# A change to a kernel

A Trainium2 kernel in raw Bass. Each change is traced through the code before it is run; then its result is given, and at the end why.

## The inputs

The reference program's inputs, by name, type and shape:

~~~text
L0_attn_x: float32 [2, 1024, 128]
L0_attn_w_down_q: float32 [64, 128]
L0_attn_w_down_kv: float32 [64, 128]
L0_attn_w_up_q: float32 [1024, 64]
L0_attn_w_up_k: float32 [1024, 64]
L0_attn_w_up_v: float32 [1024, 64]
L0_attn_w_out: float32 [128, 1024]
L0_attn_ln_scale: float32 [128]
L0_attn_ln_bias: float32 [128]
L0_ffn_gate_w: float32 [128, 8]
L0_ffn_gate_b: float32 [8]
L0_ffn_w1: float32 [8, 128, 512]
L0_ffn_b1: float32 [8, 512]
L0_ffn_w2: float32 [8, 512, 128]
L0_ffn_b2: float32 [8, 128]
L0_c: float32 [2, 128]
L0_wmod: float32 [128, 768]
~~~

## The kernel

This version passes the check below. Parts that the changes do not touch are left out, as marked.

~~~python
from contextlib import ExitStack
import numpy as np
import concourse.bass as bass
from concourse import mybir
ALU = mybir.AluOpType
ACT = mybir.ActivationFunctionType
AX = mybir.AxisListType
F32 = mybir.dt.float32
F32R = mybir.dt.float32r
I32 = mybir.dt.int32
P = 128
B, S, D = 2, 1024, 128
H, DH, LAT = 16, 64, 64
NT = B * S // P
TB = S // P
HP = H // 2
NPAIR = B * HP
HALF = 512
NSTEP = 2 * TB
E, F = 8, 512
NSL = 24
EPS = 1e-5
SCALE = 0.125
def ge(eng, sem, value):
    if not (isinstance(value, int) and value <= 0):
        eng.wait_ge(sem, value)
def ge_all(eng, *waits):
    for _, v in waits:
        if not isinstance(v, int):
            eng.compute_val(v)
    for sem, v in waits:
        ge(eng, sem, v)
def build(nc, t, out, dbg=None):
    ctx = ExitStack()
    with ctx:
        def sb(name, shape, dt=F32):
            return ctx.enter_context(nc.sbuf_tensor(name, shape, dt))
        def pb(name, shape=(P, HALF), dt=F32):
            return ctx.enter_context(nc.psum_tensor(name, list(shape), dt))
        def sem(name):
            return ctx.enter_context(nc.semaphore(name))
# ... lines 42 to 62 left out
        cos_sb = sb("cos_sb", [P, S])
        sin_sb = sb("sin_sb", [P, S])
        wqk = sb("wqk", [P, 2, P])
        us = sb("us", [P, 2, S])
        vs = sb("vs", [P, 2, S])
        xh = sb("xh", [P, 2, S], F32R)
# ... lines 69 to 82 left out
        rd_dram = nc.dram_tensor("rd_dram", [2, 2, HALF], F32, kind="Internal").ap()
        o_dram = nc.dram_tensor("o_dram", [NPAIR, P, S], F32, kind="Internal").ap()
# ... lines 85 to 115 left out
        xs_dram = nc.dram_tensor("xs_dram", [NSL * P, D], F32, kind="Internal").ap()
        ys_dram = nc.dram_tensor("ys_dram", [NSL * P, D], F32, kind="Internal").ap()
# ... lines 118 to 120 left out
        ps_x = pb("ps_x")
        names = ("init modps modsb silu crep bst mvr std rstd xn h0r hnx trp tre cps cev lps lev c "
                 "dve pool scores exp pv add maxps maxr nm u uev den denev rcp mul oev rope gps gev yps yev ytp ybk h2x h2tp h2te lgp lgx ex2 pre rtd cnt xwx sc ga xtp xte hps hev_a hev_d yo yoe fin"
                 ).split()
        s = {n: sem("s_" + n) for n in names}
        d_in, d_in2, d_in3 = sem("d_in"), sem("d_in2"), sem("d_in3")
        d_w = sem("d_w")
        d_cv = sem("d_cv")
        d_swap = [sem("d_swap0"), sem("d_swap1")]
        d_pq = [sem("d_pq0"), sem("d_pq1")]
        d_p2 = [sem("d_p20"), sem("d_p21")]
        d_m = [sem("d_m0"), sem("d_m1")]
        d_d1 = sem("d_d1")
# ... lines 134 to 143 left out
        def n_score(p, st, h):
            return 32 * p + 2 * st + h + 1
        def n_add(p, st, h):
            half, kt = divmod(st, TB)
            return 28 * p + 14 * half + 2 * (max(kt, 1) - 1) + h + 1
        def step_before(p, st, n):
            st -= n
            if st < 0:
                p, st = p - 1, st + NSTEP
            return None if isinstance(p, int) and p < 0 else (p, st)
        def pairs(eng, body):
            body(0, 0)
            with eng.Fori(1, NPAIR - 3, 2) as p:
                body(p, 1)
                body(p + 1, 0)
            for q in range(NPAIR - 3, NPAIR):
                body(q, q % 2)
        def last(p):
            return isinstance(p, int) and p >= NPAIR - 1
        def last2(p):
            return isinstance(p, int) and p >= NPAIR - 2
        MAXN = [0, 0, 0, 0, 3, 3, 3, 3, 4, 3, 3, 3, 3, 4, 0, 0]
        @block.tensor
        def _(pe):
            pe.wait_ge(s["crep"], 1)
            pe.wait_ge(d_in3, 80)
            for b in range(B):
                for n in range(2):
                    nc.tensor.matmul(ps_s[2 * b + n][:, 0:3 * D], c_rep[:, b, :], wmod_sb[:, n * 3 * D:(n + 1) * 3 * D],
                                     start=True, stop=True).then_inc(s["modps"], 1)
            pe.wait_ge(d_vo, 32)
            for n in range(2):
                for j in range(4):
                    for h in range(2):
# ... lines 178 to 189 left out
            for g in range(4):
                pe.wait_ge(s["tre"], g + 1)
                nc.tensor.matmul(ps_s[g][:], wd_sb[:], hT[:, g * HALF:(g + 1) * HALF],
                                 start=True, stop=True).then_inc(s["cps"], 1)
            pe.wait_ge(s["gev"], 2)
            for g in range(2):
                for n in range(8):
                    k = 8 * g + n
                    ins = nc.tensor.matmul(ps_m[g][:, n * LAT:(n + 1) * LAT], hT[:, k * P:(k + 1) * P],
                                           wd_sb[:, LAT:2 * LAT], start=True, stop=True)
                ins.then_inc(s["lps"], 1)
            def up(q, j):
                h, half = divmod(j, 2)
                if j == 0:
                    ge(pe, s["denev"], 2 * q - 3)
                ge(pe, s["uev"], 4 * q + j)
                if j == 0:
                    pe.wait_ge(d_w, 64 * (q + 1))
                nc.tensor.matmul(ps_x[:], wqk[:, h, :], cT[:, bass.ds((q // HP) * S + half * HALF, HALF)],
                                 start=True, stop=True).then_inc(s["u"], 1)
            def maxima(q, par, n):
                h, r = divmod(n, 16)
                qt, kh = divmod(r, 2)
                if r == 0:
                    pe.wait_ge(d_pq[h], 64 * (q + 1))
                ge(pe, s["maxr"], 32 * q + n - 1)
                qs = qq[:, par, h, :].rearrange("p (m t) -> p t m", t=TB)
                nc.tensor.matmul(ps_m[n % 2][:], qs[:, qt, :], kk[:, par, h, kh * HALF:(kh + 1) * HALF],
                                 start=True, stop=True).then_inc(s["maxps"], 1)
            def score(p, par, st, h):
                half, kt = divmod(st, TB)
                if st == 0:
                    pe.wait_ge(d_p2[h], 32 * (p + 1))
                before = step_before(p, st, 2)
                if before:
                    ge(pe, s["exp"], n_score(*before, h))
                bank = ps_s[2 * (st % 2) + h]
                nc.tensor.matmul(bank[:], kk[:, par, h, kt * P:(kt + 1) * P], qq[:, par, h, half * HALF:(half + 1) * HALF],
                                 start=True, stop=False)
                if st == 0:
                    pe.wait_ge(d_m[h], 16 * (p + 1))
                nc.tensor.matmul(bank[:], k2[0:65, par, h, kt * P:(kt + 1) * P], q2[0:65, par, h, half * HALF:(half + 1) * HALF],
                                 start=False, stop=True).then_inc(s["scores"], 1)
            def pv(p, par, st):
                half, kt = divmod(st, TB)
                if st == 0:
                    pe.wait_ge(d_cv, 16 * (p + 1))
                if kt == 0:
                    ge(pe, s["oev"], 2 * p + half)
                for h in range(2):
                    pe.wait_ge(s["exp"], n_score(p, st, h))
                    ins = nc.tensor.matmul(ps_o[64 * h:64 * h + 64, :], cv[:, par, kt, :], probs[:, st % 4, h, :],
                                           start=(kt == 0), stop=(kt == TB - 1))
                ins.then_inc(s["pv"], 1)
            def denominators(p, half):
                pe.wait_ge(s["add"], n_add(p, TB * half + TB - 1, 1))
                for h in range(2):
                    ins = nc.tensor.matmul(ps_x[32 * h:32 * h + 32, :], ones[:], acc[:, half, h, :], start=True, stop=True)
                ins.then_inc(s["den"], 1)
            for j in range(4):
                if j == 0:
                    pe.wait_ge(s["cev"], 4)
                up(0, j)
            for n in range(32):
                maxima(0, 0, n)
            for j in range(4):
                up(1, j)
            def pair(p, par):
                for st in range(NSTEP):
                    score(p, par, st, 0)
                    score(p, par, st, 1)
                    if not last(p):
                        for n in range(sum(MAXN[:st]), sum(MAXN[:st + 1])):
                            maxima(p + 1, 1 - par, n)
                    if st > 0:
                        pv(p, par, st - 1)
                    if st == 2 and not (isinstance(p, int) and p == 0):
                        pe.wait_ge(s["uev"], 4 * (p + 2) if not last(p) else 4 * NPAIR)
                        denominators(p - 1, 1)
                    if st == 10:
                        if isinstance(p, int) and p == 0:
                            pe.wait_ge(s["uev"], 8)
                        else:
                            pe.wait_ge(s["denev"], 2 * p)
                        denominators(p, 0)
                    if st in (11, 12, 13) and not last2(p):
                        up(p + 2, st - 11)
                if not last2(p):
                    up(p + 2, 3)
                pv(p, par, NSTEP - 1)
            pairs(pe, pair)
            pe.wait_ge(s["denev"], 2 * NPAIR - 1)
            denominators(NPAIR - 1, 1)
            def project(g):
                pe.wait_ge(d_on[g % 2], 16 * (g // 2 + 1))
                for j in range(HP):
                    ins = nc.tensor.matmul(ps_s[g % 2][:], g_all[:, j, :], on[g % 2][:, j, :],
                                           start=(j == 0), stop=(j == HP - 1))
                ins.then_inc(s["yps"], 1)
            def attn_back(g):
                pe.wait_ge(s["yev"], g + 1)
                if g >= 2:
                    pe.wait_ge(s["ybk"], g - 1)
                for n in range(4):
                    ins = nc.tensor.transpose(ps_s[2 + g % 2][:, n * P:(n + 1) * P], aT[:, g % 2, n * P:(n + 1) * P], ident[:])
                ins.then_inc(s["ytp"], 1)
            def logits(g):
# ... lines 297 to 307 left out
                ins.then_inc(s["lgp"], 1)
            pe.wait_ge(s["oev"], 2 * NPAIR)
            for g in range(5):
                if g < 4:
# ... lines 312 to 318 left out
            def slots_T(k, n):
                ge(pe, s["xte"], k - 1)
                nc.tensor.transpose(ps_m[n % 2][:, 0:P], xs[:, k, :], ident[:]).then_inc(s["xtp"], 1)
            pe.wait_ge(d_xs, 16)
            def up_e(k, n):
                pe.wait_ge(s["xte"], k + 1)
                pe.wait_ge(d_wp[n], 12 * (k - n) + 48)
                ge(pe, s["hev_a"], k - 1)
                ge(pe, s["hev_d"], k - 1)
                for c in range(4):
                    ins = nc.tensor.matmul(ps_s[n % 2 + (c & 2)][:, c * P:(c + 1) * P], w1_sb[n][:, c * P:(c + 1) * P], xT[n % 2],
                                           start=True, stop=True)
                ins.then_inc(s["hps"], 1)
            def down_e(k, n):
                pe.wait_ge(s["hev_a"], k + 1)
                pe.wait_ge(s["hev_d"], k + 1)
                ge(pe, s["yoe"], k - 1)
                for c in range(4):
                    ins = nc.tensor.matmul((ps_o, ps_x)[n % 2][:, 0:D], hid[n % 2][:, c * P:(c + 1) * P],
                                           w2_sb[n][:, c * P:(c + 1) * P], start=(c == 0), stop=(c == 3))
                ins.then_inc(s["yo"], 1)
# ... lines 340 to 346 left out
        def _(act):
            act.wait_ge(d_in, 16)
            nc.scalar.activation(c_e[:, 0, :], c_col[:], ACT.Exp, scale=-1.0).then_inc(s["silu"], 1)
            for n in range(4):
                act.wait_ge(s["modps"], n + 1)
                dst = mod[:, n // 2, 3 * (n % 2):3 * (n % 2) + 3, :].rearrange("p a d -> p (a d)")
                nc.scalar.copy(dst, ps_s[n][:, 0:3 * D]).then_inc(s["modsb"], 1)
            for n in range(2):
                act.wait_ge(s["gps"], n + 1)
                nc.scalar.copy(g_all[:, 4 * n:4 * n + 4, :].rearrange("p j d -> p (j d)"), ps_m[n][:]).then_inc(s["gev"], 1)
            for r in range(2):
                act.wait_ge(s["std"], r + 1)
                nc.scalar.activation(sd[:, 1, :], sd[:, 0, :], ACT.Sqrt).then_inc(s["rstd"], 1)
            act.wait_ge(d_in3, 80)
            for g in range(4):
                act.wait_ge(s["trp"], g + 1)
                nc.scalar.activation(hT[:, g * HALF:(g + 1) * HALF], ps_s[g % 4][:], ACT.Identity,
                                     bias=lns[:, 1:2], scale=lns[:, 0:1]).then_inc(s["tre"], 1)
            for g in range(4):
                act.wait_ge(s["cps"], g + 1)
                nc.scalar.copy(cT[:, g * HALF:(g + 1) * HALF], ps_s[g][:]).then_inc(s["cev"], 1)
            def up_out(q, j):
                h, half = divmod(j, 2)
                act.wait_ge(s["u"], 4 * q + j + 1)
                if half == 0:
                    ge(act, d_swap[h], 64 * q)
                    ge(act, s["rope"], 5 * (2 * q - 2 + h) + 5)
                nc.scalar.copy(us[:, h, half * HALF:(half + 1) * HALF], ps_x[:]).then_inc(s["uev"], 1)
            def expo(p, st, h):
                act.wait_ge(s["scores"], n_score(p, st, h))
                before = step_before(p, st, 4)
                if before:
                    bp, bst_ = before
                    if h == 0:
                        act.wait_ge(s["pv"], 16 * bp + bst_ + 1)
                    act.wait_ge(s["add"], n_add(bp, bst_, h))
                nc.scalar.activation(probs[:, st % 4, h, :], ps_s[2 * (st % 2) + h][:], ACT.Exp,
                                     scale=SCALE).then_inc(s["exp"], 1)
            def o_out(p, half):
                act.wait_ge(s["pv"], 16 * p + 8 * half + 8)
                ge(act, d_sp[half], 16 * p)
                nc.scalar.copy(ou[:, half, :], ps_o[:]).then_inc(s["oev"], 1)
            act.wait_ge(s["gps"], 2)
            for q in range(2):
                for j in range(4):
                    up_out(q, j)
            def pair(p, par):
                for st in range(NSTEP):
                    expo(p, st, 0)
                    expo(p, st, 1)
                    if st == 8:
                        o_out(p, 0)
                    if st in (12, 13, 14) and not last2(p):
                        up_out(p + 2, st - 12)
                if not last2(p):
                    up_out(p + 2, 3)
                o_out(p, 1)
            pairs(act, pair)
            for g in range(-1, 4):
                if g < 3:
                    n = g + 1
                    act.wait_ge(s["yps"], n + 1)
                    if n >= 2:
                        act.wait_ge(s["ytp"], n - 1)
                    nc.scalar.copy(aT[:, n % 2, :], ps_s[n % 2][:]).then_inc(s["yev"], 1)
                if g >= 0:
                    act.wait_ge(s["std"], 3 + g)
                    nc.scalar.activation(sd[:, 1, 4 * g:4 * g + 4], sd[:, 0, 4 * g:4 * g + 4], ACT.Sqrt).then_inc(s["rstd"], 1)
                    act.wait_ge(s["h2tp"], g + 1)
                    nc.scalar.copy(h2T[:, g * HALF:(g + 1) * HALF], ps_m[g % 2][:]).then_inc(s["h2te"], 1)
            act.wait_ge(s["lgx"], 1)
            nc.scalar.activation(rt[:, 1, :, :], rt[:, 0, :, :], ACT.Exp).then_inc(s["ex2"], 1)
            for k in range(NSL):
                n = k % 4
                act.wait_ge(s["xtp"], k + 1)
                ge(act, s["hps"], k - 1)
                nc.scalar.copy(xT[n % 2], ps_m[n % 2][:, 0:P]).then_inc(s["xte"], 1)
                act.wait_ge(s["hps"], k + 1)
                ge(act, s["yo"], k - 1)
                for c in range(2):
                    ins = nc.scalar.activation(hid[n % 2][:, c * P:(c + 1) * P], ps_s[n % 2][:, c * P:(c + 1) * P], ACT.Relu,
# ... lines 428 to 430 left out
        def _(pool):
            nc.gpsimd.memset(ident[:], 0.0).then_inc(s["pool"], 1)
            pool.wait_ge(s["pool"], 1)
            nc.gpsimd.affine_select(out=ident[:], in_=ident[:], compare_op=ALU.not_equal, fill=1.0, base=0,
                                    pattern=[[-1, P]], channel_multiplier=1).then_inc(s["init"], 1)
            nc.gpsimd.memset(ones_sq[:], 1.0)
            nc.gpsimd.memset(zero[:], 0.0).then_inc(s["pool"], 1)
            pool.wait_ge(s["pool"], 2)
            nc.gpsimd.affine_select(out=tri[:], in_=ones_sq[:], compare_op=ALU.is_gt, fill=0.0, base=0,
                                    pattern=[[1, P]], channel_multiplier=-1)
            nc.gpsimd.iota(rev[:], [[-1, E]], base=E, channel_multiplier=0, allow_small_or_imprecise_dtypes=True)
            nc.gpsimd.iota(thr[:], [[P, NT]], base=0, channel_multiplier=0, allow_small_or_imprecise_dtypes=True)
            nc.gpsimd.iota(tix[:], [[1, NSL]], base=0, channel_multiplier=0,
                           allow_small_or_imprecise_dtypes=True).then_inc(s["init"], 1)
            def add(p, st, h):
                half, kt = divmod(st, TB)
                pool.wait_ge(s["exp"], n_score(p, st, h))
                if kt == 1:
                    first = probs[:, (st - 1) % 4, h, :]
                    ge(pool, s["den"], 2 * p + half - 1)
                else:
                    first = acc[:, half, h, :]
                    pool.wait_ge(s["add"], n_add(p, st, h) - 2)
                nc.gpsimd.tensor_tensor(acc[:, half, h, :], first, probs[:, st % 4, h, :], ALU.add).then_inc(s["add"], 1)
            def pair(p, par):
                for st in range(NSTEP):
                    if st % TB:
                        add(p, st, 0)
                        add(p, st, 1)
            pairs(pool, pair)
            pool.wait_ge(s["xwx"], 1)
            pool.wait_ge(s["sc"], 1)
            pool.wait_ge(d_zero, 16 * NSL)
            for k in range(NT):
                nc.gpsimd.indirect_dma_start(out=xs_dram, out_offset=bass.IndirectOffsetOnAxis(ap=slot[:, k:k + 1], axis=0),
                                             in_=xw[:, k, :], in_offset=None).then_inc(d_sc, 16)
            for n in range(4):
                pool.wait_ge(d_ys[n], 16 * (NSL // 4))
            for k in range(NT):
                nc.gpsimd.indirect_dma_start(out=yg[:, k, :], out_offset=None, in_=ys_dram,
                                             in_offset=bass.IndirectOffsetOnAxis(ap=slot[:, k:k + 1], axis=0)).then_inc(d_yg, 16)
        @block.vector
        def _(dve):
            seq = [0]
            def then(ins):
                seq[0] += 1
                ins.then_inc(s["dve"], 1)
                dve.wait_ge(s["dve"], seq[0])
# ... lines 479 to 485 left out
            then(nc.vector.reciprocal(c_e[:, 2, :], c_e[:, 1, :]))
            then(nc.vector.tensor_tensor(c_e[:, 0, :], c_e[:, 2, :], c_col[:], ALU.mult))
            for b in range(B):
                ins = nc.vector.tensor_copy(c_rep[:, b, :], c_e[:, 0, b:b + 1].to_broadcast([P, P]))
            ins.then_inc(s["crep"], 1)
            def normalise(dst, src, arrived):
# ... lines 492 to 502 left out
                for k in range(NT):
                    ins = nc.vector.tensor_scalar(dst[:, k, :], src[:, k, :], mv[:, k, 0:1], sd[:, 0, k:k + 1],
                                                  ALU.subtract, ALU.mult)
                    if dst is hn:
                        ins.then_inc(s["hnx"], 1)
                return ins
            rounds = [0]
            def x_here(k):
                if k == 0:
                    dve.wait_ge(d_in2, 64)
# ... lines 513 to 515 left out
            for b in range(B):
                tb = slice(b * TB, (b + 1) * TB)
                then(nc.vector.tensor_tensor(h0[:, tb, :], h0[:, tb, :], mod[:, b, 1:2, :].to_broadcast([P, TB, D]), ALU.mult))
                then(nc.vector.tensor_tensor(h0[:, tb, :], h0[:, tb, :], mod[:, b, 0:1, :].to_broadcast([P, TB, D]), ALU.add))
            normalise(hn, h0, lambda k: None)
            for b in range(B):
                gates = mod[:, b, 2:6:3, :]
                then(nc.vector.tensor_scalar(g_tmp[:, b, :, :], gates, 0.0, 2.0, ALU.is_ge, ALU.mult))
                then(nc.vector.tensor_scalar(g_abs[:, b, :, :], gates, -1.0, 0.25, ALU.mult, ALU.max))
                then(nc.vector.tensor_tensor(gates, gates, g_abs[:, b, :, :], ALU.max))
                then(nc.vector.scalar_tensor_tensor(out=gates, in0=g_tmp[:, b, :, :], scalar=-1.0, in1=gates,
                                                    op0=ALU.add, op1=ALU.mult))
            for g in range(2):
                dve.wait_ge(s["lps"], g + 1)
                nc.vector.tensor_copy(c_all[:, 8 * g:8 * g + 8, :].rearrange("p a l -> p (a l)"),
                                      ps_m[g][:]).then_inc(s["lev"], 1)
            def rope(q, h):
                n = 5 * (2 * q + h)
                dve.wait_ge(s["uev"], 4 * q + 2 * h + 2)
                dve.wait_ge(d_swap[h], 64 * (q + 1))
                ge(dve, d_pq[h], 64 * q)
                ge(dve, d_p2[h], 32 * q)
                nc.vector.tensor_tensor(us[:, h, :], us[:, h, :], cos_sb[:], ALU.mult).then_inc(s["rope"], 1)
                nc.vector.tensor_tensor(vs[:, h, :], vs[:, h, :], sin_sb[:], ALU.mult).then_inc(s["rope"], 1)
                dve.wait_ge(s["rope"], n + 2)
                nc.vector.tensor_tensor(us[:, h, :], us[:, h, :], vs[:, h, :], ALU.add).then_inc(s["rope"], 1)
                dve.wait_ge(s["rope"], n + 3)
                nc.vector.tensor_copy(xh[:, h, :], us[:, h, :]).then_inc(s["rope"], 1)
                dve.wait_ge(s["rope"], n + 4)
                nc.vector.tensor_tensor(vs[:, h, :], us[:, h, :], xh[:, h, :].bitcast(F32), ALU.subtract).then_inc(s["rope"], 1)
            def reduce_max(q, n):
                h, r = divmod(n, 16)
                qt, kh = divmod(r, 2)
                dve.wait_ge(s["maxps"], 32 * q + n + 1)
                if r == 0:
                    ge(dve, s["nm"], 2 * q + h - 1)
                nc.vector.reduce_max(mx[:, h, kh, qt:qt + 1], ps_m[n % 2][:], AX.X).then_inc(s["maxr"], 1)
            def neg_max(q, h):
                dve.wait_ge(s["maxr"], 32 * q + 16 * (h + 1))
                ge(dve, d_m[h], 16 * q)
                nc.vector.tensor_reduce(nm[:, h, :], mx[:, h, :, :].rearrange("p k t -> p t k"), AX.X, ALU.max,
                                        negate=True).then_inc(s["nm"], 1)
            def den_out(p, half):
                dve.wait_ge(s["den"], 2 * p + half + 1)
                ge(dve, d_d1, 32 * (2 * p + half))
                nc.vector.tensor_copy(den[:], ps_x[0:64, :]).then_inc(s["denev"], 1)
            def recip(p, half):
                dve.wait_ge(d_d1, 32 * (2 * p + half + 1))
                nc.vector.reciprocal(rc[:, half, :, :], denc[:, half, :, :]).then_inc(s["rcp"], 1)
            def divide(p, half):
                dve.wait_ge(d_d3, 32 * (2 * p + half + 1))
                dve.wait_ge(s["oev"], 2 * p + half + 1)
                nc.vector.tensor_tensor(ou[:, half, :], ou[:, half, :], rr[:, half, :], ALU.mult).then_inc(s["mul"], 1)
            dve.wait_ge(d_in3, 80)
            rope(0, 0)
            rope(0, 1)
            for n in range(32):
                reduce_max(0, n)
                if n % 16 == 15:
                    neg_max(0, n // 16)
            rope(1, 0)
            def pair(p, par):
                if not last(p):
                    rope(p + 1, 1)
                first = isinstance(p, int) and p == 0
                for st in range(2, NSTEP):
                    if st == 2 and not first:
                        den_out(p - 1, 1)
                    if st == 11:
                        den_out(p, 0)
                    if not last(p):
                        for n in range(sum(MAXN[:st]), sum(MAXN[:st + 1])):
                            reduce_max(p + 1, n)
                            if n % 16 == 15:
                                neg_max(p + 1, n // 16)
                    if st == 5 and not first:
                        recip(p - 1, 1)
                    if st == 9 and not first:
                        divide(p - 1, 1)
                    if st == 13:
                        recip(p, 0)
                if not last2(p):
                    rope(p + 2, 0)
                divide(p, 0)
            pairs(dve, pair)
            den_out(NPAIR - 1, 1)
            recip(NPAIR - 1, 1)
            divide(NPAIR - 1, 1)
            def block_out(g):
                b = g // 2
                ts = slice(4 * g, 4 * g + 4)
                wide = lambda m: mod[:, b, m:m + 1, :].to_broadcast([P, 4, D])
                dve.wait_ge(s["ytp"], g + 1)
                a_ps = ps_s[2 + g % 2][:].rearrange("p (t d) -> p t d", d=D)
                ins = nc.vector.tensor_tensor(h0[:, ts, :], a_ps, h0[:, ts, :], ALU.add)
                ins.then_inc(s["ybk"], 1)
                dve.wait_ge(s["ybk"], g + 1)
                then(nc.vector.tensor_tensor(h0[:, ts, :], h0[:, ts, :], wide(2), ALU.mult))
                then(nc.vector.tensor_tensor(x_sb[:, ts, :], x_sb[:, ts, :], h0[:, ts, :], ALU.add))
                for k in range(4 * g, 4 * g + 4):
                    ins = nc.vector.bn_stats(bst[:, k, :], x_sb[:, k, :])
# ... lines 617 to 623 left out
                for k in range(4 * g, 4 * g + 4):
                    ins = nc.vector.tensor_scalar(h2[:, k, :], x_sb[:, k, :], mv[:, k, 0:1], sd[:, 0, k:k + 1],
                                                  ALU.subtract, ALU.mult)
                then(ins)
                then(nc.vector.tensor_tensor(h2[:, ts, :], h2[:, ts, :], wide(4), ALU.mult))
                nc.vector.tensor_tensor(h2[:, ts, :], h2[:, ts, :], wide(3), ALU.add).then_inc(s["h2x"], 1)
            for g in range(4):
                block_out(g)
# ... lines 632 to 636 left out
            V = nc.vector
            then(V.tensor_tensor(lg[:], ps_o[:, 0:NT * E].rearrange("p (t e) -> p t e", e=E), row(gb_sb[:]), ALU.add))
            then(V.reduce_max(rs[:, 0, :], lg[:], AX.X))
            V.tensor_tensor(rt[:, 0], lg[:], tok(0), ALU.subtract).then_inc(s["lgx"], 1)
            dve.wait_ge(s["ex2"], 1)
            then(V.reduce_sum(rs[:, 1, :], rt[:, 1], AX.X))
            then(V.reciprocal(rs[:, 2, :], rs[:, 1, :]))
            then(V.tensor_tensor(lg[:], rt[:, 1], tok(2), ALU.mult))
            then(V.reduce_max(rs[:, 3, :], lg[:], AX.X))
            then(V.tensor_tensor(rt[:, 2], lg[:], tok(3), ALU.is_equal))
            then(V.tensor_tensor(rt[:, 3], rt[:, 2], row(rev[:]), ALU.mult))
            then(V.reduce_max(rs[:, 4, :], rt[:, 3], AX.X))
            then(V.tensor_tensor(rt[:, 4], rt[:, 3], tok(4), ALU.is_equal))
            then(V.scalar_tensor_tensor(out=rt[:, 5], in0=rt[:, 4], scalar=-2.0, in1=lg[:], op0=ALU.mult, op1=ALU.add))
            then(V.reduce_max(rs[:, 5, :], rt[:, 5], AX.X))
            then(V.tensor_tensor(rt[:, 6], rt[:, 5], tok(5), ALU.is_equal))
# ... lines 653 to 698 left out
            for k in range(NSL):
# ... lines 700 to 702 left out
                for c in range(2, 4):
                    ins = V.tensor_scalar(hid[n % 2][:, c * P:(c + 1) * P], ps_s[2 + n % 2][:, c * P:(c + 1) * P],
                                          b1_sb[:, n, c:c + 1], 0.0, ALU.add, ALU.max)
                ins.then_inc(s["hev_d"], 1)
                dve.wait_ge(s["yo"], k + 1)
                ge(dve, d_ys[n], 16 * (k // 4))
                V.tensor_tensor(ys[:, n, :], (ps_o, ps_x)[n % 2][:, 0:D], b2_sb[:, n, :], ALU.add).then_inc(s["yoe"], 1)
            dve.wait_ge(d_yg, 16 * NT)
            for g in range(4):
                b = g // 2
                ts = slice(4 * g, 4 * g + 4)
                then(V.tensor_tensor(yg[:, ts, :], yg[:, ts, :], mod[:, b, 5:6, :].to_broadcast([P, 4, D]), ALU.mult))
                V.tensor_tensor(x_sb[:, ts, :], x_sb[:, ts, :], yg[:, ts, :], ALU.add).then_inc(s["fin"], 1)
        @block.sync
        def _(sp):
# ... lines 718 to 723 left out
            sp.dma_start(wd_sb[:], t["wd"]).then_inc(d_in3, 16)
            sp.dma_start(cos_sb[:], t["cos"]).then_inc(d_in3, 16)
            sp.dma_start(sin_sb[:], t["sin"]).then_inc(d_in3, 16)
            sp.dma_start(wuv_sb, t["wuv"]).then_inc(d_vo, 16)
            sp.dma_start(wo_sb, t["wo"]).then_inc(d_vo, 16)
            sp.dma_start(gw_sb[:], t["gate_w"]).then_inc(d_gw, 16)
            sp.dma_start(gb_sb[:], t["gate_b"].to_broadcast([P, E])).then_inc(d_gw, 16)
            def weights(q):
                ge_all(sp,
                       (s["u"], 4 * q),
                       (s["c"], 1))
                j = q % HP
                for h in range(2):
                    sp.dma_start(wqk[0:64, h, 0:64], t["wq"][j, h]).then_inc(d_w, 16)
                    sp.dma_start(wqk[64:128, h, 64:128], t["wk"][j, h]).then_inc(d_w, 16)
            def values(q, par):
                ge_all(sp,
                       (s["pv"], 16 * (q - 1)),
                       (s["lev"], 2))
                b = q // HP
                sp.dma_start(cv[:, par, :, :], c_all[:, bass.ds(b * TB, TB), :]).then_inc(d_cv, 16)
            def swap(q, h):
                ge_all(sp,
                       (s["uev"], 4 * q + 2 * h + 2),
                       (d_p2[h], 32 * q),
                       (d_pq[h], 64 * q))
                for a in range(4):
                    c = a ^ 1
                    sp.dma_start(vs[32 * a:32 * a + 32, h, :], us[32 * c:32 * c + 32, h, :]).then_inc(d_swap[h], 16)
            def place(q, par, h):
                ge_all(sp,
                       (s["rope"], 5 * (2 * q + h) + 5),
                       (s["scores"], 32 * (q - 1)))
                xf = xh[:, h, :].bitcast(F32)
                lo = vs[:, h, :]
                sp.dma_start(qq[0:64, par, h, :].bitcast(F32), xf[0:64, :]).then_inc(d_pq[h], 16)
                sp.dma_start(qq[64:128, par, h, :].bitcast(F32), xf[0:64, :]).then_inc(d_pq[h], 16)
                sp.dma_start(kk[0:64, par, h, :].bitcast(F32), xf[64:128, :]).then_inc(d_pq[h], 16)
                sp.dma_start(kk[64:128, par, h, :].bitcast(F32), lo[64:128, :]).then_inc(d_pq[h], 16)
                sp.dma_start(q2[0:64, par, h, :].bitcast(F32), lo[0:64, :]).then_inc(d_p2[h], 16)
                sp.dma_start(k2[0:64, par, h, :].bitcast(F32), xf[64:128, :]).then_inc(d_p2[h], 16)
            def max_row(q, par, h):
                ge_all(sp,
                       (s["nm"], 2 * q + h + 1),
                       (s["scores"], 32 * (q - 1)))
                sp.dma_start(q2[64:65, par, h, :].bitcast(F32), nm[:, h, :].bitcast(F32)).then_inc(d_m[h], 16)
            def den_cols(p, half):
                sp.wait_ge(s["denev"], 2 * p + half + 1)
                for h in range(2):
                    sp.dma_start(denc[:, half, h, :], den[32 * h:32 * h + 1, :]).then_inc(d_d1, 16)
            def inv_rows(p, half):
                sp.wait_ge(s["rcp"], 2 * p + half + 1)
                sp.dma_start(rd_dram[half].rearrange("h (p f) -> p h f", f=4), rc[:, half, :, :]).then_inc(d_d2, 16)
            def inv_spread(p, half):
                sp.wait_ge(d_d2, 16 * (2 * p + half + 1))
                for h in range(2):
                    sp.dma_start(rr[64 * h:64 * h + 64, half, :],
                                 rd_dram[half, h:h + 1, :].to_broadcast([64, HALF])).then_inc(d_d3, 16)
            def spill(p, half):
                ge_all(sp,
                       (s["mul"], 2 * p + half + 1),
                       (s["mul"], 1))
                sp.dma_start(o_dram[p, :, half * HALF:(half + 1) * HALF], ou[:, half, :]).then_inc(d_sp[half], 16)
            sp.wait_ge(s["c"], 1)
            weights(0)
            weights(1)
            sp.wait_ge(s["lev"], 2)
            values(0, 0)
            for h in range(2):
                swap(0, h)
            for h in range(2):
                place(0, 0, h)
            swap(1, 0)
            for h in range(2):
                max_row(0, 0, h)
            swap(1, 1)
            def pair(p, par):
                first = isinstance(p, int) and p == 0
                if not last(p):
                    place(p + 1, 1 - par, 0)
                    values(p + 1, 1 - par)
                if not last2(p):
                    weights(p + 2)
                if not last(p):
                    place(p + 1, 1 - par, 1)
                if not first:
                    den_cols(p - 1, 1)
                    inv_rows(p - 1, 1)
                    inv_spread(p - 1, 1)
                if not last(p):
                    max_row(p + 1, 1 - par, 0)
                if not first:
                    spill(p - 1, 1)
                den_cols(p, 0)
                if not last2(p):
                    swap(p + 2, 0)
                inv_rows(p, 0)
                if not last(p):
                    max_row(p + 1, 1 - par, 1)
                inv_spread(p, 0)
                if not last2(p):
                    swap(p + 2, 1)
                spill(p, 0)
            pairs(sp, pair)
            p = NPAIR - 1
            den_cols(p, 1)
            inv_rows(p, 1)
            inv_spread(p, 1)
            spill(p, 1)
            sp.wait_ge(s["init"], 2)
            for k in range(NSL):
                sp.dma_start(xs_dram[k * P:(k + 1) * P, :], zero[:]).then_inc(d_zero, 16)
            ge_all(sp,
                   (d_sp[0], 16 * NPAIR),
                   (d_sp[1], 16 * NPAIR))
            for g in range(4):
                b, half = divmod(g, 2)
                if g >= 2:
                    sp.wait_ge(s["yps"], g - 1)
                sp.dma_start(on[g % 2], o_dram[b * HP:(b + 1) * HP, :, half * HALF:(half + 1) * HALF].rearrange("j p n -> p j n")
                             ).then_inc(d_on[g % 2], 16)
            sp.wait_ge(s["sc"], 2)
# ... lines 846 to 859 left out
            for j in range(NSL - 4, NSL):
                sp.wait_ge(s["yoe"], j + 1)
                sp.dma_start(ys_dram[j * P:(j + 1) * P, :], ys[:, j % 4, :]).then_inc(d_ys[j % 4], 16)
            if out is not None:
                for g in range(4):
                    sp.wait_ge(s["fin"], g + 1)
# ... lines 866 to 868 left out
            if dbg:
                n = 0
                for name, src in (("o", o_dram), ("h0", h0), ("mod", mod), ("cT", cT), ("qq",qq),("kk",kk),("q2",q2),("k2",k2)):
                    if name in dbg:
                        a = src[:] if name != "o" else src
                        if name in ("qq","kk","q2","k2"): a = src[0:64].bitcast(F32)
                        sp.dma_start(dbg[name], a).then_inc(d_dbg, 16)
                        n += 16
                sp.wait_ge(d_dbg, n)
def tables():
    inv_freq = 1.0 / 10000.0 ** (np.arange(0, DH, 2, dtype=np.float32) / DH)
    freqs = np.outer(np.arange(S, dtype=np.float32), inv_freq)
    cos = np.concatenate([np.cos(freqs), np.cos(freqs)], -1)[:, ::2].T
    sin = np.concatenate([np.sin(freqs), np.sin(freqs)], -1)[:, ::2].T
    return (np.ascontiguousarray(np.concatenate([cos] * 4), dtype=np.float32),
            np.ascontiguousarray(np.concatenate([-sin, sin] * 2), dtype=np.float32))
def layout(i):
    def up(w):
        w = np.asarray(w).reshape(HP, 2, DH // 2, 2, LAT).transpose(0, 1, 4, 3, 2)
        return np.ascontiguousarray(w.reshape(HP, 2, LAT, DH))
# ... lines 889 to 906 left out
def kernel(**inputs):
    import concourse.bacc as bacc
    from concourse.bass_utils import run_bass_kernel_spmd
    nc = bacc.Bacc("TRN2", target_bir_lowering=False, num_devices=1)
    arrays = layout(inputs)
    aps = {n: nc.dram_tensor(f"in_{n}", a.shape, mybir.dt.from_np(a.dtype), kind="ExternalInput").ap()
           for n, a in arrays.items()}
    out = nc.dram_tensor("out_dram", [B * S, D], F32, kind="ExternalOutput").ap()
    build(nc, aps, out)
    r = run_bass_kernel_spmd(nc, [{f"in_{n}": a for n, a in arrays.items()}], core_ids=[0])
    return r.results[0]["out_dram"].reshape(B, S, D)
~~~

## The check

Each version is built for the chip and then run in the instruction-level simulator with its race detector on. The run must end, and the outputs must be finite and agree with the reference within bounds. A version can fail by a data race, a semaphore race, a deadlock, NaN or inf, wrong values, a read of memory that it has not written, or a refusal by the build. The simulator fills memory that was never written with NaN and refuses most reads of bytes that still belong to an earlier tile. The race detector takes semaphore waits and drains, with what follows from them, as order. Queue order serves between TensorE's matmuls and transposes, except in the row-tile case below; on another engine it does not order a compute instruction's write after an earlier compute instruction's read, whatever the distance. It also counts as data races, when nothing orders them, two engines on one PSUM bank and 32-partition quadrant, reads included; two matmuls from different row tiles of one tiling mode into one bank and quadrant; and two Pool instructions in which different Q7 cores both read or both write the same 16 partitions, the cores being counted from each operand's start partition. A wait on an engine's compute instruction covers its earlier compute instructions. Most reads of SBUF or PSUM bytes last written under another tensor's name are refused, padding included.

## Change 1, to the kernel above

~~~diff
--- before.py
+++ after.py
@@ -162,7 +162,8 @@
             return isinstance(p, int) and p >= NPAIR - 1
         def last2(p):
             return isinstance(p, int) and p >= NPAIR - 2
-        MAXN = [0, 0, 0, 0, 3, 3, 3, 3, 4, 3, 3, 3, 3, 4, 0, 0]
+        MAXN = [0, 0, 0, 2, 3, 3, 3, 3, 3, 3, 3, 3, 3, 3, 0, 0]
+        UP_STEPS = (6, 7, 8, 9)
         @block.tensor
         def _(pe):
             pe.wait_ge(s["crep"], 1)
@@ -201,7 +202,7 @@
             def up(q, j):
                 h, half = divmod(j, 2)
                 if j == 0:
-                    ge(pe, s["denev"], 2 * q - 3)
+                    ge(pe, s["denev"], 2 * q - 4)
                 ge(pe, s["uev"], 4 * q + j)
                 if j == 0:
                     pe.wait_ge(d_w, 64 * (q + 1))
@@ -255,29 +256,31 @@
             for j in range(4):
                 up(1, j)
             def pair(p, par):
+                first = isinstance(p, int) and p == 0
                 for st in range(NSTEP):
+                    todo = [] if last(p) else list(range(sum(MAXN[:st]), sum(MAXN[:st + 1])))
                     score(p, par, st, 0)
+                    for n in todo[:1]:
+                        maxima(p + 1, 1 - par, n)
                     score(p, par, st, 1)
-                    if not last(p):
-                        for n in range(sum(MAXN[:st]), sum(MAXN[:st + 1])):
-                            maxima(p + 1, 1 - par, n)
+                    for n in todo[1:2]:
+                        maxima(p + 1, 1 - par, n)
                     if st > 0:
                         pv(p, par, st - 1)
-                    if st == 2 and not (isinstance(p, int) and p == 0):
-                        pe.wait_ge(s["uev"], 4 * (p + 2) if not last(p) else 4 * NPAIR)
+                    elif not first:
+                        pv(p - 1, 1 - par, NSTEP - 1)
+                    for n in todo[2:]:
+                        maxima(p + 1, 1 - par, n)
+                    if st == 2 and not first:
+                        ge(pe, s["denev"], 2 * p - 1)
                         denominators(p - 1, 1)
+                    if st in UP_STEPS and not last2(p):
+                        up(p + 2, st - UP_STEPS[0])
                     if st == 10:
-                        if isinstance(p, int) and p == 0:
-                            pe.wait_ge(s["uev"], 8)
-                        else:
-                            pe.wait_ge(s["denev"], 2 * p)
+                        pe.wait_ge(s["uev"], 4 * NPAIR if last2(p) else 4 * (p + 3))
                         denominators(p, 0)
-                    if st in (11, 12, 13) and not last2(p):
-                        up(p + 2, st - 11)
-                if not last2(p):
-                    up(p + 2, 3)
-                pv(p, par, NSTEP - 1)
             pairs(pe, pair)
+            pv(NPAIR - 1, 1, NSTEP - 1)
             pe.wait_ge(s["denev"], 2 * NPAIR - 1)
             denominators(NPAIR - 1, 1)
             def project(g):
@@ -370,7 +373,7 @@
                 act.wait_ge(s["u"], 4 * q + j + 1)
                 if half == 0:
                     ge(act, d_swap[h], 64 * q)
-                    ge(act, s["rope"], 5 * (2 * q - 2 + h) + 5)
+                    ge(act, s["rope"], 10 * (2 * q - 2 + h) + 10)
                 nc.scalar.copy(us[:, h, half * HALF:(half + 1) * HALF], ps_x[:]).then_inc(s["uev"], 1)
             def expo(p, st, h):
                 act.wait_ge(s["scores"], n_score(p, st, h))
@@ -394,14 +397,14 @@
                 for st in range(NSTEP):
                     expo(p, st, 0)
                     expo(p, st, 1)
+                    if st == 0 and not (isinstance(p, int) and p == 0):
+                        o_out(p - 1, 1)
                     if st == 8:
                         o_out(p, 0)
-                    if st in (12, 13, 14) and not last2(p):
-                        up_out(p + 2, st - 12)
-                if not last2(p):
-                    up_out(p + 2, 3)
-                o_out(p, 1)
+                    if st in UP_STEPS and not last2(p):
+                        up_out(p + 2, st - UP_STEPS[0])
             pairs(act, pair)
+            o_out(NPAIR - 1, 1)
             for g in range(-1, 4):
                 if g < 3:
                     n = g + 1
@@ -529,20 +532,28 @@
                 dve.wait_ge(s["lps"], g + 1)
                 nc.vector.tensor_copy(c_all[:, 8 * g:8 * g + 8, :].rearrange("p a l -> p (a l)"),
                                       ps_m[g][:]).then_inc(s["lev"], 1)
-            def rope(q, h):
-                n = 5 * (2 * q + h)
-                dve.wait_ge(s["uev"], 4 * q + 2 * h + 2)
-                dve.wait_ge(d_swap[h], 64 * (q + 1))
-                ge(dve, d_pq[h], 64 * q)
-                ge(dve, d_p2[h], 32 * q)
-                nc.vector.tensor_tensor(us[:, h, :], us[:, h, :], cos_sb[:], ALU.mult).then_inc(s["rope"], 1)
-                nc.vector.tensor_tensor(vs[:, h, :], vs[:, h, :], sin_sb[:], ALU.mult).then_inc(s["rope"], 1)
-                dve.wait_ge(s["rope"], n + 2)
-                nc.vector.tensor_tensor(us[:, h, :], us[:, h, :], vs[:, h, :], ALU.add).then_inc(s["rope"], 1)
-                dve.wait_ge(s["rope"], n + 3)
-                nc.vector.tensor_copy(xh[:, h, :], us[:, h, :]).then_inc(s["rope"], 1)
-                dve.wait_ge(s["rope"], n + 4)
-                nc.vector.tensor_tensor(vs[:, h, :], us[:, h, :], xh[:, h, :].bitcast(F32), ALU.subtract).then_inc(s["rope"], 1)
+            def rope(q, h, half, step):
+                n = 10 * (2 * q + h) + 5 * half
+                c = slice(half * HALF, (half + 1) * HALF)
+                if half == 0:
+                    dve.wait_ge(s["uev"], 4 * q + 2 * h + 2)
+                    dve.wait_ge(d_swap[h], 64 * (q + 1))
+                    ge(dve, d_pq[h], 64 * q)
+                    ge(dve, d_p2[h], 32 * q)
+                if step == 0:
+                    nc.vector.tensor_tensor(us[:, h, c], us[:, h, c], cos_sb[:, c], ALU.mult).then_inc(s["rope"], 1)
+                if step == 1:
+                    nc.vector.tensor_tensor(vs[:, h, c], vs[:, h, c], sin_sb[:, c], ALU.mult).then_inc(s["rope"], 1)
+                if step == 2:
+                    dve.wait_ge(s["rope"], n + 2)
+                    nc.vector.tensor_tensor(us[:, h, c], us[:, h, c], vs[:, h, c], ALU.add).then_inc(s["rope"], 1)
+                if step == 3:
+                    dve.wait_ge(s["rope"], n + 3)
+                    nc.vector.tensor_copy(xh[:, h, c], us[:, h, c]).then_inc(s["rope"], 1)
+                if step == 4:
+                    dve.wait_ge(s["rope"], n + 4)
+                    nc.vector.tensor_tensor(vs[:, h, c], us[:, h, c], xh[:, h, c].bitcast(F32),
+                                            ALU.subtract).then_inc(s["rope"], 1)
             def reduce_max(q, n):
                 h, r = divmod(n, 16)
                 qt, kh = divmod(r, 2)
@@ -567,18 +578,25 @@
                 dve.wait_ge(s["oev"], 2 * p + half + 1)
                 nc.vector.tensor_tensor(ou[:, half, :], ou[:, half, :], rr[:, half, :], ALU.mult).then_inc(s["mul"], 1)
             dve.wait_ge(d_in3, 80)
-            rope(0, 0)
-            rope(0, 1)
+            ROPE = [(h, half, step) for h in range(2) for half in range(2) for step in range(5)]
+            for piece in ROPE:
+                rope(0, *piece)
             for n in range(32):
                 reduce_max(0, n)
                 if n % 16 == 15:
                     neg_max(0, n // 16)
-            rope(1, 0)
+            for piece in ROPE:
+                rope(1, *piece)
             def pair(p, par):
-                if not last(p):
-                    rope(p + 1, 1)
                 first = isinstance(p, int) and p == 0
-                for st in range(2, NSTEP):
+                rest = list(ROPE)
+                def rope_on(n):
+                    for _ in range(n if not last2(p) else 0):
+                        if rest:
+                            rope(p + 2, *rest.pop(0))
+                for st in range(NSTEP):
+                    if st == 1 and not first:
+                        divide(p - 1, 0)
                     if st == 2 and not first:
                         den_out(p - 1, 1)
                     if st == 11:
@@ -588,16 +606,17 @@
                             reduce_max(p + 1, n)
                             if n % 16 == 15:
                                 neg_max(p + 1, n // 16)
+                            if st >= 10:
+                                rope_on(1)
                     if st == 5 and not first:
                         recip(p - 1, 1)
                     if st == 9 and not first:
                         divide(p - 1, 1)
                     if st == 13:
                         recip(p, 0)
-                if not last2(p):
-                    rope(p + 2, 0)
-                divide(p, 0)
+                rope_on(20)
             pairs(dve, pair)
+            divide(NPAIR - 1, 0)
             den_out(NPAIR - 1, 1)
             recip(NPAIR - 1, 1)
             divide(NPAIR - 1, 1)
@@ -752,7 +771,7 @@
                     sp.dma_start(vs[32 * a:32 * a + 32, h, :], us[32 * c:32 * c + 32, h, :]).then_inc(d_swap[h], 16)
             def place(q, par, h):
                 ge_all(sp,
-                       (s["rope"], 5 * (2 * q + h) + 5),
+                       (s["rope"], 10 * (2 * q + h) + 10),
                        (s["scores"], 32 * (q - 1)))
                 xf = xh[:, h, :].bitcast(F32)
                 lo = vs[:, h, :]
@@ -794,37 +813,39 @@
             for h in range(2):
                 place(0, 0, h)
             swap(1, 0)
+            swap(1, 1)
             for h in range(2):
                 max_row(0, 0, h)
-            swap(1, 1)
             def pair(p, par):
                 first = isinstance(p, int) and p == 0
                 if not last(p):
                     place(p + 1, 1 - par, 0)
-                    values(p + 1, 1 - par)
+                    place(p + 1, 1 - par, 1)
+                if not first:
+                    spill(p - 1, 0)
                 if not last2(p):
                     weights(p + 2)
                 if not last(p):
-                    place(p + 1, 1 - par, 1)
+                    values(p + 1, 1 - par)
                 if not first:
                     den_cols(p - 1, 1)
                     inv_rows(p - 1, 1)
                     inv_spread(p - 1, 1)
+                if not last2(p):
+                    swap(p + 2, 0)
                 if not last(p):
                     max_row(p + 1, 1 - par, 0)
                 if not first:
                     spill(p - 1, 1)
+                if not last2(p):
+                    swap(p + 2, 1)
                 den_cols(p, 0)
-                if not last2(p):
-                    swap(p + 2, 0)
                 inv_rows(p, 0)
                 if not last(p):
                     max_row(p + 1, 1 - par, 1)
                 inv_spread(p, 0)
-                if not last2(p):
-                    swap(p + 2, 1)
-                spill(p, 0)
             pairs(sp, pair)
+            spill(NPAIR - 1, 0)
             p = NPAIR - 1
             den_cols(p, 1)
             inv_rows(p, 1)
~~~

### Trace

Step 1. The hunks, in order.
- `MAXN` is redistributed and `UP_STEPS = (6, 7, 8, 9)` is added.
- `up`: its first wait drops from `denev` 2q-3 to 2q-4 (bank `ps_x`).
- PE `pair`: maxima are spread between scores, `pv(p,15)` moves to step 0 of the next pair, ups move to steps 6-9, and the waits before both `denominators` calls change.
- ACT: the `up_out` rope count becomes 10 per head, and `o_out(p-1,1)` and `up_out` move.
- DVE: `rope` is cut into 20 pieces, `divide(p,0)` moves to step 1 of the next pair, and ropes for p+2 run inside and at the end of pair p.
- SP: `place` uses the new count, and the start-up and pair queues are reordered (`spill`, `swap`, `values`).

Step 2. `MAXN`: 2 at step 3 and ten 3s at steps 4-13 give 32. PE, DVE and the `maxr` count agree. n=15 falls at step 8 (running sums 2, 5, 8, 11, 14, 17). Closed.

Step 3. Rope counts. One head has two halves of five increments, so `rope(q,h)` ends at 10*(2q+h)+10, which is what `place` waits for. `up_out(2,0)` waits 10*2+10 = 30, the end of `rope(1,0)`. Inside a half, n is 10*(2q+h)+5*half; steps 2, 3 and 4 wait n+2, n+3 and n+4. For (0,0,1), n=5, and the waits 7, 8, 9 cover its own multiplies, add and copy. Half 1 lacks the swap and place waits, but half 0 made them earlier on the same engine and they cover the whole head. `us`, `vs` and `xh` are ordered.

Step 4. Does the moved `pv(p,15)` break `ps_o`, `probs` or `cv`? `pv(p+1,0)` at step 1 waits `oev` 2(p+1), so `o_out(p,1)` has read the bank. ACT runs that `o_out` after `expo(p+1,0,*)`, whose scores PE issues before `pv(p,15)`; no cycle. `values(p+1)` waits `pv` 16p, which includes `pv(p-1,15)`, the last reader of that `cv` parity. `expo(p+1,3)` waits for `pv(p,15)`, which step 0 has issued. Closed.

Step 5. Can the new queues deadlock? Start-up: SP now reaches `swap(1,1)` before `max_row(0,0)`. It needs `uev` 8, hence PE's 32 maxima and `up(1,j)`; DVE does those reductions before any `rope(1,...)`. Nothing there needs `max_row`. Middle pair, p=5: SP does `place(6,0)`, `place(6,1)` (ropes finished in DVE pair 4), `spill(4,0)` (divide at DVE step 1), `weights(7)`, `values(6)`, then the chain through `recip(4,1)` at DVE step 5. `swap(7,0)` needs ups at PE steps 6 and 7, `max_row(6,0)` needs step 8, `spill(4,1)` needs DVE step 9, `swap(7,1)` needs PE step 9. DVE's first rope piece at step 10 needs `swap(7,0)`; its eleventh, at step 13, needs `swap(7,1)`. Neither SP entry waits on `den_out(5,0)`, which DVE reaches at step 11. Last pair: `spill(14,0)`, then `den_cols(14,1)`; the tail has `divide(15,0)` before `den_out(15,1)`, matching `spill(15,0)`. No cycle.

Step 6. `ou` and `rr`: `o_out(p,0)` waits `d_sp[0]` 16p, that is, `spill(p-1,0)`. `inv_spread(p,0)` follows `recip(p,0)` at DVE step 13, later than `divide(p-1,0)` at step 1, so `rr[:, 0]` is not overwritten early. `mul` counts rise in the order that `spill` expects. Closed.

Step 7. `ps_x` in a middle pair, p=5. At step 2, `ge(pe, s["denev"], 2 * p - 1)` is 9: `den_out(4,0)` has finished; earlier ups were covered by the previous pair's `uev` wait. `denominators(4,1)` writes. At step 6, `up(7,0)` waits `denev` 2*7-4 = 10, so `den_out(4,1)` has read. Step 10 waits `uev` 4*8 = 32, the last copy of `up(7)`. Then `denominators(5,0)` writes. Ordered. For p=0 the `denev` value is 0 and no earlier denominator exists.

Step 8. What carries this when `last2(p)` skips the ups? The old line was `pe.wait_ge(s["denev"], 2 * p)`; the new step 10 has only `pe.wait_ge(s["uev"], 4 * NPAIR if last2(p) else 4 * (p + 3))`. NPAIR is 16. For p=14, `uev` 64 says nothing of `den_out(13,1)`. However PE runs `maxima(15, n)` with `ge(pe, s["maxr"], 32 * q + n - 1)`; n=2 at step 4 waits 481, the first `reduce_max(15, 0)`, which DVE issues at step 3 after `den_out(13,1)` at step 2. A wait on an engine's compute instruction covers its earlier compute instructions, so p=14 is ordered.

Step 9. For p=15 there are neither ups nor maxima. `denominators(14,1)` at step 2 writes `ps_x[0:64]`; DVE's `den_out(14,1)` reads `ps_x[0:64, :]` and brings `denev` to 30. At step 10 `denominators(15,0)` writes the same partitions after `uev` 64, long met. Does some other wait bring DVE's read across?
- `add` for (15,7,1): Pool waits on `exp`, `add` and `den`. `den` 30 is PE's own write, not DVE's read.
- `exp`: ACT waits on `scores`, `pv` and `add`, none from DVE.
- `pv(15,8)` at step 9 waits `oev` 31, `o_out(15,0)`. That waits `d_sp[0]` 240, so `spill(14,0)`, so `mul` 29, which is `divide(14,0)`. DVE issues this at step 1, before `den_out(14,1)` at step 2, so it does not cover the later read.
- `o_out(14,1)` waits `d_sp[1]` 224, `spill(13,1)`, older still.
- `d_p2`, `d_m` and `d_cv` for pair 15 were loaded in SP pair 14, ahead of `den_cols(14,1)`; their DVE sources are older too.
- `denev` 29 at step 2 covers only `den_out(14,0)`; the wait for 31 comes after `pairs`.
No chain orders the read before the write.

Step 10. Severity. PE writes bank `ps_x`, quadrants 0 and 1, while DVE may read them; the Trainium skill's PSUM page makes a TensorE write and a VectorE read of one bank and quadrant a collision that the hardware does not arbitrate. In simulated time eight steps usually separate them, so values may survive, but the detector goes by semaphore order.

Step 11. Operands: the rope slices are 512-column fp32 or fp32r views of the same tensors, both inputs from partition 0, with no new memory or name. Nothing for the build to refuse is visible.

Step 12. Weighing: queues, counts and the other buffers close. The one fault is certain by order on every schedule: the `denev` 30 wait is lost in the last pair, where no `up` or `maxima` replaces it. The forecast is a data race on `ps_x` between `den_out(14,1)` and `denominators(15,0)`.

Verdict before the run: it fails with a data race (chance of passing: 5 in 100).

### Result

The version failed with a data race.

~~~text
PsumBankConflict: PSUM bank conflict (core 0): PE WRITE(ps_x) and the earlier DVE READ(ps_x) both use PSUM bank 7, partitions 0-31, and nothing orders them: the earlier instruction is DVE instruction #1076 and engine PE is only synchronized with DVE instructions through #1075.
Prior Instruction I-6009 : DVE TensorCopy wait:S[d_d1]>=928 out=[dt.float32@den_set:[[512, 64], [1, 512]]] in=[dt.float32@ps_x_set:[[512, 64], [1, 512]]]  update:S[s_denev]++1
Current Instruction I-1872 :  PE Matmult wait:S[s_add]>=434 out=[dt.float32@ps_x_set:[[512, 32], [1, 512]]] in=[dt.float32@acc_set:[[2048, 128], [1, 512]], dt.float32@ones_set:[[32, 128], [1, 32]]] start_tensor_calc=True stop_tensor_calc=True tile_size=(128, 32) tile_position=(0, 0) 
~~~

## Trying a fix

Step 9 found this. The DVE line's d_d1>=928 is 32*29, den_out(14,1), reading ps_x as DVE #1076; the PE line's add>=434 is n_add(15,7,1), denominators(15,0). PE is synchronized only through #1075. Step 10 needs denev 2*p, here 30, restored.

~~~diff
--- before.py
+++ after.py
@@ -278,4 +278,5 @@
                         up(p + 2, st - UP_STEPS[0])
                     if st == 10:
+                        ge(pe, s["denev"], 2 * p)
                         pe.wait_ge(s["uev"], 4 * NPAIR if last2(p) else 4 * (p + 3))
                         denominators(p, 0)
~~~

For p=15 the wait is for 30, the increment of den_out(14,1), so the read precedes the write. DVE reaches it at step 2 and needs nothing from PE step 10, so no cycle arises. For p=0 the helper skips the wait; earlier pairs already met it through up or maxima. The next denev increment needs denominators(p,0), after the wait. The run got as far as pair 15, so the remaining risk lies mostly in the tail. Chance of passing: 91 in 100.

The patched version passed the check.

The run confirms that `ge(pe, s["denev"], 2 * p)` closes the fault and hides no second one in the simulator; the patched version was not run on a chip. It cures: PE waits for 30 in the last pair. In pairs 1 to 14 the wait repeats order already held, so no overlap and no part of the change is given up. The tail's wait for 31 needs no mending.

## Why change 1 failed

The PSUM page of the Trainium skill decides the case: a TensorE write and a VectorE read of one bank and quadrant must be guarded by a semaphore. Before the change the wait on `denev` 2p at step 10 guarded these lines in each pair after the first. A chip has nothing to order them either; if they overlap, it raises a collision and the read mostly gets wrong data. Whether they would overlap was not run.

The trace in hindsight. Step 9 decided it, with step 8 separating pair 14 from pair 15. One count in step 9 does not belong to the chain it is given for: `den` 30 is indeed PE's own increment, but it is not the count that this chain waits for. On the way to `add` (15,7,1), Pool waits in `add(15, 1, h)` for `den` 2·15 + 0 − 1 = 29, from `denominators(14, 0)`; 30 is waited for only at step 9 of the pair. The conclusion stands, since neither carries the DVE read.

Recounted and sound: 481, 31, 240, 29 and 224. Step 10's remark that eight steps usually separate the accesses is a guess that the results do not test. The pass of the patched version supports the queue reading of step 5 in the simulator.

To carry over. When a direct wait on a buffer's reader is replaced by one that relies on intermediate work, check the last iterations, where that work is skipped and the replacement count is already met.
